# A change to a kernel

A Trainium2 kernel in raw Bass. Each change is traced through the code before it is run; then its result is given, and at the end why.

## The kernel

This version passes the check below. Parts that the changes do not touch are left out, as marked.

~~~python
from contextlib import ExitStack
import concourse.bass as bass
from concourse import mybir
P = 128
F32 = mybir.dt.float32
BF16 = mybir.dt.bfloat16
I32 = mybir.dt.int32
ALU = mybir.AluOpType
ACT = mybir.ActivationFunctionType
AX = mybir.AxisListType.X
DVE = mybir.EngineType.DVE
PE = mybir.EngineType.PE
# ... lines 13 to 26 left out
def gnn(nc, x, src, dst, edge_attr, edge_type, conv_w, attn_l, attn_r, h_bias, gcn_w, gcn_b, cluster,
        eps, ee_w1, ee_b1, ee_w2, ee_b2, w1, b1, g1, be1, w2, b2, g2, be2, w3, b3, bn_g, bn_b,
        gamma, beta, w_l, b_l, w_r, out):
    N, D = x.shape
    E = src.shape[0]
    R, H, _, DH = conv_w.shape
    RH = R * H
    K = gcn_w.shape[1]
# ... lines 35 to 37 left out
    NT = -(-N // P)
    NJ = NT // 2
    NTAIL = N - (NT - 1) * P
    NPAD = NT * P
    LB, LT = 4, 125
    T = LB * LT
    IT = T // 10
# ... lines 45 to 50 left out
    NB = 20
    NS = T // NB
    HB_ = H * NB
    assert NS * NB == T and R * RW * 2 + 4096 <= 8256
    PAD_DST = 8000.0
# ... lines 56 to 62 stand in the diff
            return ctx.enter_context(nc.sbuf_tensor(name, shape, dt))
        def sem(name):
            return ctx.enter_context(nc.semaphore(name))
        PS = ctx.enter_context(nc.psum_tensor("PS", [P, 8, 512], F32))
        X = sb("X", [P, NT, D])
        SUMS = sb("SUMS", [P, 5, AW])
        SL = sb("SL", [P, 10, D])
        OHB = sb("OHB", [P, 1280])
        AL = sb("AL", [P, 2048])
        BG = sb("BG", [P, 15872])
        DREL = sb("DREL", [P, T + 5])
# ... lines 74 to 79 stand in the diff
        EPSC = sb("EPSC", [P, 1])
        W1A = sb("W1A", [ED + 1, D])
# ... lines 82 to 91 left out
        DG = sb("DG", [P, NT])
        COL = sb("COL", [P, 16])
# ... lines 94 to 96 left out
        QC = sb("QC", [LT, 4, LB])
        QI = sb("QI", [LT, 2, LB], I32)
        ONES = sb("ONES", [P, P])
        ACC, HS = SUMS[:, 0:3, :], SUMS[:, 3:5, :]
        AG = SUMS[:, 1:3, :]
        DEG = SUMS[:, 0, :]
        B2C, B1C, CSUM, CB2, SC2 = COL[:, 0:2], COL[:, 2:4], COL[:, 4:6], COL[:, 6:8], COL[:, 8:9]
        ACF = ACC.rearrange("p a n -> p (a n)")
        HSF = HS.rearrange("p a n -> p (a n)")
        SLF = SL[:, :, :].rearrange("p a n -> p (a n)")
        WALL = ACF[:, 0:4096].rearrange("p (c n) -> p c n", c=2)
        ATT = ACF[:, 4096:8192].rearrange("p (i n) -> p i n", i=2)
# ... lines 109 to 111 left out
        RELQ = HSF[0:LT, 6304:6560].bitcast(BF16)
# ... lines 113 to 115 left out
        DF, SF = (SLF[0:LT, 1536 + 512 * i:2048 + 512 * i] for i in range(2))
# ... lines 117 to 125 left out
        FS, MX, GX = (HSF[0:HB_, 128 + P * i:256 + P * i] for i in range(3))
        ARG, EXS = HSF[0:HB_, 512:513 + P], HSF[0:HB_, 704:705 + P]
# ... lines 128 to 133 stand in the diff
        RB = SA[:, 6144:6784].bitcast(BF16).rearrange("p (h e) -> p h e", h=2)
        QR = SA[0:1, 6784:6784 + T].bitcast(I32)
# ... lines 136 to 140 left out
        HTR = BG[:, 15360:15872].rearrange("p (i c n) -> p i c n", i=2, c=2)
        CSR = AL[:, D:2 * D].rearrange("p (c n) -> p c n", c=2)
# ... lines 143 to 145 left out
        Y = AL[:, 960:960 + NT * K].rearrange("p (t k) -> p t k", k=K)
        HM = [BG[:, 15104:15616], AL[:, 1260:1772], BG[:, 15616:15872]]
        Z = AL[:, 1260:1260 + NT * K].rearrange("p (t k) -> p t k", k=K)
        ZM = AL[:, 1560:1560 + NT]
# ... lines 150 to 158 left out
        HIN = OHB[:, 0:512].rearrange("p (i c n) -> p i c n", i=2, c=2)
        H2R = OHB[:, 512:1024].rearrange("p (i n) -> p i n", i=2)
# ... lines 161 to 167 stand in the diff
            if name not in S:
# ... lines 169 to 177 stand in the diff
        PS_CARRY = PS[0:HB_, 5, 0:2]
        PS_EX = PS[:, 6, 0:HB_]
        PS_RESC = PS[:, 6, 128:131]
# ... lines 181 to 187 stand in the diff
            ins.then_inc(s(name), 1)
            eng.wait_ge(s(name), value)
        def pairs(eng, step=None, per=0):
# ... lines 191 to 207 left out
        def bc(ap, shape):
            return ap.broadcast_to(shape)
        def rows(d, t):
            return d[bass.ds(t * P, P), :]
        block = ctx.enter_context(nc.Block())
        @block.sync
        def _(sp):
            def load(dst_ap, src_ap, name):
                sp.dma_start(dst_ap, src_ap).then_inc(s(name), 16)
            def row(ap, n):
                return ap.partition_broadcast(n)
            sp.wait_ge(s("edge_pads"), 4)
# ... lines 220 to 233 left out
            sp.wait_ge(s("x_tail_zero"), 1)
            load(X[0:NTAIL, NT - 1, :], x[(NT - 1) * P:N, :], "x_in")
# ... lines 236 to 243 stand in the diff
                load(EW2[:, :, :], ee_w2.rearrange("(c p) n -> p c n", p=P), "small_in")
# ... lines 245 to 250 left out
                for c in range(2):
# ... lines 252 to 258 stand in the diff
            sp.wait_ge(s("rel_out"), 16)
            with sp.Fori(0, IT) as u:
# ... lines 261 to 267 stand in the diff
            for t, a in ((BR[0], b1), (B3R, b3), (GNR, bn_g), (BNR, bn_b)):
                load(t, row(a, P), "mlp_in")
            ea_even = edge_attr[0:EFULL * P, :].rearrange("(v q p) f -> p v q f", q=2, p=P)
            def edge_rows(par, u, last):
                sp.wait_ge(s("ea_used"), IT * par + u + 1)
# ... lines 273 to 279 left out
            sp.wait_ge(s("f0_done"), NT)
# ... lines 281 to 283 left out
            for q in range(NT // 5):
                sp.wait_ge(s("n2_hr"), 5 * q + 5)
# ... lines 286 to 291 left out
            sp.wait_ge(s("agg_ps"), 3 * T + 20)
            load(BR[1], row(b2, P), "mlp_late")
            load(W3S, w3.rearrange("(c p) n -> p c n", p=P), "mlp_late")
            for j in pairs(sp):
                for i in range(2):
                    sp.wait_ge(s(f"h2r_free{i}"), j + 1)
                    load(H2R[:, i, :], rows(h2_d, 2 * j + i), f"h2r_in{i}")
            for i in range(2):
                sp.wait_ge(s(f"m_y{i}"), NJ)
            for w, a in ((0, w_l), (1, w_r)):
# ... lines 302 to 311 stand in the diff
                load(out[5 * q * P:(5 * q + n) * P, :].rearrange("(t p) d -> p t d", p=P), X[:, 5 * q:5 * q + n, :], "out")
            load(out[(NT - 1) * P:N, :], X[0:NTAIL, NT - 1, :], "out")
            sp.wait_ge(s("out"), 16 * (NT // 5 + 1))
            for i in range(2):
                sp.wait_ge(s(f"stage_out{i}"), 16 * NJ)
            sp.wait_ge(s("y_out"), 16)
        @block.gpsimd
        def _(pool):
            step = Steps(pool, s("pool_steps"))
            step(pool.memset(IDENT[:, :], 0.0))
            pool.affine_select(out=IDENT[:, :], in_=IDENT[:, :], compare_op=ALU.not_equal, fill=1.0, base=0,
                               pattern=[[-1, P]], channel_multiplier=1).then_inc(s("const_ready"), 1)
            pool.iota(IOTA[:, :], pattern=[[1, P]], base=0, channel_multiplier=0,
                      allow_small_or_imprecise_dtypes=True).then_inc(s("const_ready"), 1)
            pool.iota(IOTP[:, :], pattern=[[P, 2]], base=0, channel_multiplier=1,
                      allow_small_or_imprecise_dtypes=True).then_inc(s("const_ready"), 1)
            def gather(g, table, width):
                for t in range(T):
                    if t % 5 == 0:
                        pool.wait_ge(s("agg_ps"), T * (g - 1) + t + 5)
                    pool.indirect_dma_start(
                        SLOTS[t // 10 % 2][:, t % 10, 0:width], None, table,
                        bass.IndirectOffsetOnAxis(ap=IDXS[:, t:t + 1], axis=0),
                    ).then_inc(gath[t // 5 % 4], 16)
            def gather_feat(table):
                for t in range(T):
                    if t % 5 == 0 and t >= 3 * NB:
                        pool.wait_ge(s("agg_ps"), t - 3 * NB + 5 + 20)
# ... lines 340 to 345 left out
            step(pool.affine_select(out=SEL[:, 0, :], in_=SEL[:, 0, :], compare_op=ALU.not_equal, fill=1.0, base=NB,
                                    pattern=[[-NB, P]], channel_multiplier=1))
            for c in range(2):
                v = SEL[:, 1 + c, :].rearrange("p (h n) -> p h n", h=2)
# ... lines 350 to 357 stand in the diff
            pool.wait_ge(s("y_out"), 16)
            gather(2, y_d, K)
            pool.wait_ge(s("h2_out0"), 16)
            pool.wait_ge(s("h2_out1"), 16)
# ... lines 362 to 373 stand in the diff
            def rstd(l):
# ... lines 375 to 411 left out
            def soft_take(b):
                act.wait_ge(s("ex_ps"), b + 1)
                act.activation(EXT[:, b % 2, :, 1:H + 1].rearrange("p k h -> p h k"),
                               PS_EX.rearrange("p (h k) -> p h k", h=H), ACT.Copy).then_inc(s("ex_sb"), 1)
# ... lines 416 to 429 left out
            for c in range(8):
# ... lines 431 to 437 stand in the diff
                with act.Fori(0, IT) as u:
                    n = IT * par + u
                    act.wait_ge(s("ea_used"), n + 2)
                    act.activation(EAT[0:ED, 0:4, :], PS[0:ED, 2, :].rearrange("p (k n) -> p k n", k=4), ACT.Copy)
                    act.activation(EAT[0:ED, 4, :], PS[0:ED, 6, D:D + P], ACT.Copy).then_inc(s("ea_t"), 1)
                    for q in range(3):
# ... lines 444 to 452 stand in the diff
                act.activation(STRS[q // 5][:, (q % 5) * 4 * P:((q % 5) * 4 + n) * P], PS[0:K, q % 4, 0:n * P],
                               ACT.Copy).then_inc(s("g1_st"), 1)
# ... lines 455 to 487 left out
            for i in range(2):
                act.wait_ge(s(f"m_y{i}"), NJ)
# ... lines 490 to 492 left out
            rstd(4)
# ... lines 494 to 512 stand in the diff
            for bank, q in ((4, 0), (5, 2)):
                for b in range(LB):
# ... lines 515 to 520 left out
            def turn_ring(l, t):
                pe.wait_ge(s(f"n{l}_hr"), t + 1)
                if t >= 4:
# ... lines 524 to 530 stand in the diff
                if t >= 2:
# ... lines 532 to 537 left out
                        last.then_inc(s("elr_ps"), 1)
# ... lines 539 to 545 stand in the diff
                    last = pe.matmul(PS[:, 4 + q, :], HT[:, c, t * P:(t + 1) * P], WALL[:, c, q * 512:(q + 1) * 512],
                                     start=(c == 0), stop=(c == 1))
                last.then_inc(s("tab_ps"), 1)
            def er_half(u, h, qs):
                pe.wait_ge(s("oht_ready"), 2 * u + h + 3)
                pe.wait_ge(s("er_done"), 2 * u + h + 1)
                for k in range(5):
                    o = PS[:, h, k * 3 * RH:(k + 1) * 3 * RH]
                    q = qs[5 * h + k]
                    pe.matmul(o, OHT[:, h, 0, k * P:(k + 1) * P], ERB[:, bass.ds(q, 3 * RH)], start=True, stop=False)
# ... lines 556 to 562 stand in the diff
                if halves * 4 * NT <= n * 2 * IT:
                    u, h = halves // 2, halves % 2
                    if h == 0:
                        _, qs = nc.values_load_multi_w_load_instructions(
                            QR[:, 10 * u:10 * u + 10], engines=[PE], min_val=0, max_val=(NT - 1) * 3 * RH,
                            skip_runtime_bounds_check_because="clamped to the last node tile when it was computed")
# ... lines 569 to 574 stand in the diff
            def soft_ends(b):
# ... lines 576 to 594 left out
            def gat_sum(b, k):
                n = NB * b + k
                bank = AGG_BANKS[n % 4]
# ... lines 598 to 602 left out
                pe.wait_ge(s("added"), n + 7)
                pe.matmul(PS[0:H + 1, bank, 0:P], EXT[:, b % 2, k, :], OH[:, k % 10, :], start=True, stop=True)
# ... lines 605 to 615 stand in the diff
                    if b + 1 < NS and k in SOFT_PE:
                        SOFT_PE[k](b + 1)
                    gat_sum(b, k)
            def edge_sums(g, par=None, beside=None):
# ... lines 620 to 627 left out
                def agg(w, b, k):
                    u = 2 * w + b
                    n = T * (g - 1) + 10 * u + k
                    bank = sum_bank(g, 10 * b + k)
# ... lines 632 to 685 left out
                step_pair(IL - 1, True)
# ... lines 687 to 693 stand in the diff
                n = min(512, AW - 512 * c)
# ... lines 695 to 703 left out
            for t in range(NT + 2):
                if t < NT:
                    turn_ring(1, t)
                if t >= 2:
                    v = t - 2
                    pe.wait_ge(s("n1_ht"), v + 1)
# ... lines 710 to 731 stand in the diff
                        pe.wait_ge(s("g1_st"), q - 3)
# ... lines 733 to 747 left out
            pe.wait_ge(s("added"), 3 * T + 10)
# ... lines 749 to 806 left out
            for w in range(2):
# ... lines 808 to 831 stand in the diff
                    pe.wait_ge(s("o_ready"), t - 7)
# ... lines 833 to 837 left out
        def _(dve):
            step = Steps(dve, s("dve_steps"))
            tt, ts, stt, cp = dve.tensor_tensor, dve.tensor_scalar, dve.scalar_tensor_tensor, dve.tensor_copy
            for t, v in ((DI, int(PAD_DST)), (SI, 0), (TI, 0)):
                dve.memset(t, v).then_inc(s("edge_pads"), 1)
            dve.memset(D80[:, NS - 1, :], int(PAD_DST)).then_inc(s("edge_pads"), 1)
            dve.memset(X[:, NT - 1, :], 0.0).then_inc(s("x_tail_zero"), 1)
# ... lines 845 to 847 left out
            v3 = lambda a: a.rearrange("t (b e) -> t b e", b=LB)
# ... lines 849 to 854 left out
            step(ts(QI[:, 1, :], QI[:, 0, :], 7, 7, ALU.logical_shift_right, ALU.logical_shift_left))
# ... lines 856 to 863 stand in the diff
            cp(IDXS[:, :], PS[:, 1, 0:T]).then_inc(s("idx_ready"), 1)
# ... lines 865 to 892 left out
            def norm_scale(l):
                dve.engine_nop().then_inc(s("norm_stats"), 1)
# ... lines 895 to 898 left out
# ... lines 899 to 906 stand in the diff
                    step(dve.tensor_reduce(AW_[:, c, a * RH:(a + 1) * RH],
# ... lines 908 to 914 stand in the diff
# ... lines 915 to 918 left out
            for q in range(4):
# ... lines 920 to 922 left out
                cp(ELS[:, 8 * q:8 * q + n, :], v[:, :, 0, :]).then_inc(s("elr_done"), 1)
# ... lines 924 to 930 stand in the diff
            step(dve.memset(er3[:, NT:NT + 1, :, :], 0.0))
            for a in range(3):
                step(cp(er3[:, 0:NT, a, :], er1))
# ... lines 934 to 940 stand in the diff
# ... lines 941 to 960 left out
            with dve.Fori(0, IT - 1) as u:
                step.enter(u, 2)
# ... lines 963 to 982 stand in the diff
                step(tt(ET.rearrange("p (h k) -> p k h", h=H), RING[:, b % 3, :, D:RW],
                        AL[:, H * NB * b:H * NB * (b + 1)].rearrange("p (k h) -> p k h", h=H), ALU.add))
                stt(out=ET, in0=ET, scalar=0.2, in1=ET, op0=ALU.mult, op1=ALU.max).then_inc(s("e_in"), 1)
# ... lines 986 to 1020 left out
            dve.sem_inc(s("added"), 10)
            SOFT_DVE = {0: soft_in, 3: soft_local, 6: soft_rows, 9: soft_shift}
            for b in range(NS):
                _, base = nc.values_load_multi_w_load_instructions(
                    BASE[:, NB * b:NB * (b + 1)], engines=[DVE], min_val=0, max_val=N,
                    skip_runtime_bounds_check_because="clamped to N when it was computed")
                for k in range(NB):
# ... lines 1028 to 1030 left out
                    if b > 0 and k == 0:
                        dve.wait_ge(s("ex_ps"), b + 1)
                        dve.wait_ge(s("added"), n + 10)
# ... lines 1034 to 1037 left out
                    dve.wait_ge(s("agg_ps"), n + 21)
# ... lines 1039 to 1045 stand in the diff
            dve.wait_ge(s("added"), T + 10)
            def edge_adds(g, par=None, beside=None):
                def one_hot(u, h):
                    k = slice(5 * (h % 2), 5 * (h % 2) + 5)
                    mine(dve, tt(OH[:, k, :], bc(IOTA[:, :].unsqueeze(1), [P, 5, P]),
                                 bc(DREL[:, bass.ds(10 * u + 5 * h, 5)].unsqueeze(2), [P, 5, P]), ALU.is_equal),
                         "oh_ready", oh_count(g, u, h))
                def add(base, bank, part, first, planes, o):
                    a = SUMS[0:part, first:first + planes, bass.ds(base, P)]
                    v = PS[0:part, bank, o:o + planes * P].rearrange("p (a n) -> p a n", a=planes)
                    return tt(a, a, v, ALU.add)
                def step_pair(w, beside=()):
                    for b in range(2):
                        u = 2 * w + b
                        one_hot(u, 1)
                        _, base = nc.values_load_multi_w_load_instructions(
                            BASE[:, bass.ds(10 * u, 10)], engines=[DVE], min_val=0, max_val=N,
                            skip_runtime_bounds_check_because="clamped to N when it was computed")
                        for k in range(10):
                            n = T * (g - 1) + 10 * u + k
                            bank = sum_bank(g, 10 * b + k)
                            hid = par is not None and k % 2 == par
                            dve.wait_ge(s("agg_ps"), n + 21)
                            dve.wait_ge(s("added"), n + 10)
                            if g == 2:
                                last = add(base[k], bank, K, 1, 1, 0)
                                if hid:
                                    last = add(base[k], bank, P, 3, 2, D)
                            else:
                                last = add(base[k], bank, P, 1, 4 if hid else 2, 0)
                            last.then_inc(s("added"), 1)
                            if (b, k) in beside:
                                beside[b, k](w)
                            if k == 6:
                                one_hot(u, 2)
                one_hot(0, 0)
                if beside:
                    with dve.Fori(0, NJ) as w:
                        step_pair(w, beside)
# ... lines 1085 to 1093 stand in the diff
                if t < NT:
# ... lines 1095 to 1108 left out
            for t in range(NT):
# ... lines 1110 to 1138 stand in the diff
                    tt(X[:, t, :], X[:, t, :], PS[:, 4 + t % 4, 0:D], ALU.add).then_inc(s("g1_done"), 1)
# ... lines 1140 to 1217 left out
            with dve.Fori(0, NJ - 1) as j:
                step.enter(j, 4 * 3 + 2 * 7 + 2)
                dense_pair(j, True)
                step.leave(NJ - 1)
# ... lines 1222 to 1253 stand in the diff
                    tt(v[:, 1:3], v[:, 1:3], bc(v[:, 0:1], [P, 2, 5 * P]), ALU.mult).then_inc(s("o_mean"), 1)
                if q >= 1:
                    for t in range(5 * q - 5, 5 * q):
                        dve.wait_ge(s("o_ps"), t + 1)
                        tt(X[:, t, :], X[:, t, :], PS[:, t % 8, 0:D], ALU.add).then_inc(s("o_ready"), 1)
# ... lines 1259 to 1282 left out
~~~

## The check

Each version is built for the chip and then run in the instruction-level simulator with its race detector on. The run must end, and the outputs must be finite and agree with the reference within bounds. A version can fail by a data race, a semaphore race, a deadlock, NaN or inf, wrong values, a read of memory that it has not written, or a refusal by the build. The simulator fills memory that was never written with NaN and refuses most reads of bytes that still belong to an earlier tile.

## Change 1, to the kernel above

~~~diff
--- before.py
+++ after.py
@@ -56,7 +56,9 @@
     feat_d = nc.dram_tensor("feat_d", (NPAD, R * RW), F32).ap()
     y_d = nc.dram_tensor("y_d", (NPAD, K), F32).ap()
     h2_d = nc.dram_tensor("h2_d", (NPAD, D), F32).ap()
-    h3_d = nc.dram_tensor("h3_d", (NPAD, D), F32).ap()
+    AD = 512 + NPAD
+    TR = T - 1
+    a_d = nc.dram_tensor("a_d", (NPAD, AD), BF16).ap()
     rel_d = nc.dram_tensor("rel_d", (T * P,), BF16).ap()
     with ExitStack() as ctx:
         def sb(name, shape, dt=F32):
@@ -74,6 +76,7 @@
         IDXST = sb("IDXST", [P, T], I32)
         IDXS = sb("IDXS", [P, T], I32)
         BASE = sb("BASE", [1, T], I32)
+        VAL = sb("VAL", [P, T], BF16)
         IDENT = sb("IDENT", [P, P])
         IOTA = sb("IOTA", [P, P])
         IOTP = sb("IOTP", [P, 2])
@@ -128,6 +131,12 @@
         SFR, SBR, KF4, KB4 = (HSF[0:1, 896 + 128 * i:896 + 128 * i + H * (NB + 1)] for i in range(4))
         CFB = HSF[0:1, 1408:1408 + 2 * HB_].rearrange("o (i n) -> o i n", i=2)
         RDN = HSF[:, 1600:1600 + NT * H].rearrange("p (t h) -> p t h", h=H)
+        KEY, MULT = HSF[:, 1760:1760 + T], HSF[:, 2260:2260 + T]
+        ZRO = HSF[:, 2816:2816 + AD // 4].bitcast(BF16)
+        TCOL = HSF[:, 4000:4000 + T]
+        IDXA = HSF[:, 4500:4500 + T].bitcast(I32)
+        SAME = HSF[:, 5000:5128].bitcast(BF16).rearrange("p (i n) -> p i n", i=2)
+        BROW = OHB[0:1, 320:320 + T]
         RING = BG[:, 0:3 * NB * RW].rearrange("p (i k n) -> p i k n", i=3, k=NB)
         HT = BG[:, 0:2 * NPAD].rearrange("p (c n) -> p c n", c=2)
         SA = BG[:, 2 * NPAD:15872]
@@ -161,7 +170,13 @@
         WRAW = HSF[:, 0:1024].rearrange("p (w o n) -> p w o n", w=2, o=2)
         WLR = HSF[:, 1024:2048].rearrange("p (w c n) -> p w c n", w=2, c=2)
         HALL = BG[:, 0:NT * D].rearrange("p (t n) -> p t n", n=D)
-        HR3 = AL[:, 0:2 * D].rearrange("p (i n) -> p i n", i=2)
+        HIMID = BG[:, 7680:15360].bitcast(BF16).rearrange("p (t a n) -> p t a n", t=NT, a=2)
+        LO = HSF[:, 2816:2816 + NT * D // 2].bitcast(BF16).rearrange("p (t n) -> p t n", t=NT)
+        REST = OHB[:, :].rearrange("p (t n) -> p t n", t=5)
+        VB = OHB[:, 0:1024].rearrange("p (c n) -> p c n", c=2)
+        AR = [(SLF[:, 512 * k:512 * k + 512] if k < 5 else AL[:, 512 * k - 2560:512 * k - 2048]).bitcast(BF16)
+              for k in range(7)]
+        GROUPS = [(1024 * g, min(1024, AD - 1024 * g)) for g in range(-(-AD // 1024))]
         GMR, BTR, BLR = (HSF[:, 2048 + D * i:2048 + D * (i + 1)] for i in range(3))
         S = {}
         def s(name):
@@ -169,9 +184,16 @@
                 S[name] = sem(name)
             return S[name]
         AGG_BANKS = [0, 1, 3, 7]
-        SAGE_BANKS = [0, 1, 6, 7]
         gath = [sem(f"gathered{k}") for k in range(4)]
         rows_in = [sem(f"rows_in{k}") for k in range(3)]
+        PE_MARKS = {n: i + 1 for i, n in enumerate((
+            "cw_ps", "base_ps", "f0_den", "n1_ps", "cb2_ps", "f1_tp", "w3_ps"))}
+        DVE_MARKS = {n: i + 1 for i, n in enumerate((
+            "relq_ready", "prep_ready", "aw_ready", "er_parts", "er_all", "base_row",
+            "gat_start", "adj_ready", "dg_in", "y_ready", "edge_start", "z_shift",
+            "z_soft"))}
+        landed = [s(n) for n in ("rb_in0", "rb_in1", "stage_out0", "stage_out1", "h2r_in0", "h2r_in1", "ea_in")]
+        before = [16 * IT] * 2 + [16 * NJ] * 4 + [2 * 16 * 2 * IT]
         PS_E = PS[0:HB_, 2, 0:P]
         PS_IOTA = PS[:, 2, P:2 * P]
         PS_FIRST, PS_LAST = (PS[0:1, 4, i * H * (NB + 1):(i + 1) * H * (NB + 1)] for i in range(2))
@@ -181,7 +203,7 @@
         def gathered(eng, g, w, b, h):
             eng.wait_ge(gath[2 * b + h], 5 * 16 * (IL * (g - 2) + w + 1))
         def sum_bank(g, t):
-            return (SAGE_BANKS if g == 4 else AGG_BANKS)[t % 4]
+            return AGG_BANKS[t % 4]
         def oh_count(g, u, h):
             return (2 * IT + 1) * (g - 1) + 2 * u + h + 1
         def mine(eng, ins, name, value):
@@ -236,8 +258,8 @@
             for c in range(2):
                 load(WALL[:, c, :].rearrange("p (r d) -> p r d", r=RH),
                      conv_w.rearrange("r h i d -> i (r h) d")[c * P:(c + 1) * P], "conv_in")
-            load(ATT[:, 0, :], row(attn_l.rearrange("r h d -> (r h d)"), P), "attn_in")
-            load(ATT[:, 1, :], row(attn_r.rearrange("r h d -> (r h d)"), P), "attn_in")
+            load(ATT[:, 0, :], row(attn_l.rearrange("r h d -> (r h d)"), P), "conv_in")
+            load(ATT[:, 1, :], row(attn_r.rearrange("r h d -> (r h d)"), P), "conv_in")
             with nc.allow_non_contiguous_dma(reason="small weight columns"):
                 load(W1A[0:ED, :], ee_w1, "small_in")
                 load(W1A[ED:ED + 1, :], ee_b1.rearrange("(o n) -> o n", o=1), "small_in")
@@ -252,7 +274,7 @@
                     load(ZR[:, 0, c * K:(c + 1) * K], cluster.rearrange("k (c p) -> c p k", p=P)[c], "small_in")
                 for i, a in enumerate((g1, be1, g2, be2)):
                     load(COL8[:, i, :], a.rearrange("(c p) -> p c", p=P), "small_in")
-            sp.wait_ge(s("relq_ready"), 1)
+            sp.wait_ge(s("dve_mark"), DVE_MARKS["relq_ready"])
             load(rel_d.rearrange("(b t e) -> t b e", b=LB, e=P), RELQ.rearrange("t (b e) -> t b e", b=LB), "rel_out")
             sp.wait_ge(s("n0_tp"), NT)
             load(HB, row(h_bias, P), "hb_in")
@@ -261,7 +283,11 @@
                 for h in range(2):
                     sp.wait_ge(s("oht_ready"), 2 * u + h + 1)
                     load(RB[:, h, :], rel_d[bass.ds((10 * u + 5 * h) * P, 5 * P)].partition_broadcast(P), f"rb_in{h}")
-            sp.wait_ge(s("y_ready"), 1)
+            sp.wait_ge(s("zero_ready"), 1)
+            for t in range(NT):
+                sp.wait_ge(s("agg_ps"), 20 + 15 * t)
+                load(rows(a_d, t).rearrange("p (a n) -> p a n", a=2), bc(ZRO.unsqueeze(1), [P, 2, AD // 2]), "a_zero")
+            sp.wait_ge(s("dve_mark"), DVE_MARKS["y_ready"])
             load(y_d.rearrange("(t p) k -> p t k", p=P), Y, "y_out")
             load(W1S, w1.rearrange("(c p) n -> p c n", p=P), "mlp_in")
             load(W2S, w2.rearrange("(c p) n -> p c n", p=P), "mlp_in")
@@ -302,10 +328,13 @@
                 load(WRAW[:, w, :, :], a.rearrange("(o p) n -> p o n", p=P), "l3_in")
             for t, a in ((GMR, gamma), (BTR, beta), (BLR, b_l)):
                 load(t, row(a, P), "l3_in")
-            for q in range(NT // 5):
-                sp.wait_ge(s("h3_rows"), q + 1)
-                load(h3_d[5 * q * P:5 * (q + 1) * P, :].rearrange("(t p) d -> p t d", p=P), HALL[:, 5 * q:5 * q + 5, :],
-                     "h3_out")
+            sp.wait_ge(s("a_set"), 16 * TR)
+            for g, (c0, w) in enumerate(GROUPS):
+                for t in range(NT):
+                    n = NT * g + t
+                    if n >= len(AR):
+                        sp.wait_ge(s("a_used"), n - len(AR) + 1)
+                    sp.dma_start(AR[n % len(AR)][:, 0:w], a_d[t * P:(t + 1) * P, c0:c0 + w])                        .then_inc(landed[n % len(AR)], 16)
             for q in range(NT // 5):
                 sp.wait_ge(s("o_ready"), 5 * q + 5)
                 n = 5 if q < NT // 5 - 1 else 4
@@ -350,8 +379,10 @@
                 step(pool.affine_select(out=v, in_=v, compare_op=ALU.not_equal, fill=1.0, base=-2 * NB * c,
                                         pattern=[[-NB, 2], [0, DH]], channel_multiplier=1))
             pool.memset(EXT, 1.0).then_inc(s("sel_ready"), 1)
+            pool.wait_ge(s("dve_mark"), DVE_MARKS["er_all"])
+            step(pool.iota(TCOL, pattern=[[1, T]], base=0, channel_multiplier=0, allow_small_or_imprecise_dtypes=True))
+            pool.memset(ZRO, 0.0).then_inc(s("zero_ready"), 1)
             pool.wait_ge(s("idx_ready"), 2)
-            pool.wait_ge(s("er_all"), 1)
             for i in range(2):
                 pool.wait_ge(s(f"stage_out{i}"), 16 * NJ)
             gather_feat(feat_d.rearrange("n (r d) -> (n r) d", r=R))
@@ -362,12 +393,17 @@
             pool.wait_ge(s("h2_out2"), 16 * (NT // 5 - 2))
             pool.wait_ge(s("n2_tp"), NT)
             gather(3, h2_d, D)
+            pool.wait_ge(s("a_zero"), 16 * NT)
+            pool.wait_ge(s("dve_mark"), DVE_MARKS["adj_ready"])
+            for t in range(TR):
+                pool.indirect_dma_start(
+                    a_d.rearrange("n (w o) -> (n w) o", o=1), bass.IndirectOffsetOnAxis(ap=IDXST[:, t:t + 1], axis=0),
+                    VAL[:, t:t + 1], None,
+                ).then_inc(s("a_set"), 16)
             for i in range(2):
                 pool.wait_ge(s(f"m_y{i}"), NJ)
                 pool.wait_ge(s(f"m_hin{i}"), NJ)
             pool.memset(AG, 0.0).then_inc(s("acc_zero"), 1)
-            pool.wait_ge(s("h3_out"), 16 * (NT // 5))
-            gather(4, h3_d, D)
         @block.scalar
         def _(act):
             step = Steps(act, s("act_steps"))
@@ -431,7 +467,7 @@
                 act.wait_ge(s("deg_ps"), c + 1)
                 n = min(512, AW - 512 * c)
                 act.activation(DEG[:, 512 * c:512 * c + n], PS[:, 4 + c % 4, 0:n], ACT.Copy).then_inc(s("deg_sb"), 1)
-            act.wait_ge(s("dg_in"), 1)
+            act.wait_ge(s("dve_mark"), DVE_MARKS["dg_in"])
             act.activation(DG[:, :], DG[:, :], ACT.Sqrt, bias=1.0).then_inc(s("dg_sqrt"), 1)
             norm_ring(1)
             def edge_hidden(par):
@@ -444,9 +480,9 @@
                         act.wait_ge(s("hid_ps"), 3 * n + q + 1)
                         act.activation(HM[q], PS[:, 4 + q, 0:512 if q < 2 else D], ACT.Relu).then_inc(s("hid_ready"), 1)
             edge_hidden(0)
-            act.wait_ge(s("z_shift"), 1)
+            act.wait_ge(s("dve_mark"), DVE_MARKS["z_shift"])
             act.activation(Z, Z, ACT.Exp).then_inc(s("z_exp"), 1)
-            act.wait_ge(s("z_soft"), 1)
+            act.wait_ge(s("dve_mark"), DVE_MARKS["z_soft"])
             for q in range(-(-NT // 4)):
                 n = min(4, NT - 4 * q)
                 act.wait_ge(s("g1_tp"), q + 1)
@@ -494,19 +530,33 @@
             for t in range(NT):
                 act.activation(HALL[:, t, :], HALL[:, t, :], ACT.Identity, scale=RS[:, t:t + 1],
                                bias=NBI[:, t:t + 1]).then_inc(s("n3_z"), 1)
-            act.wait_ge(s("h3_rows"), NT // 5)
-            with act.Fori(0, NJ) as j:
-                for i in range(2):
-                    t = 2 * j + i
-                    act.wait_ge(s("n3_tp"), t + 1)
-                    act.activation(HR3[:, i, :], HALL[:, bass.ds(t, 1), :], ACT.Copy).then_inc(s("n3_hr"), 1)
+            def split_cast(q, part, name, n):
+                act.wait_ge(s(name), n)
+                v = slice(5 * q, 5 * q + 5)
+                act.activation(LO[:, v, :] if part == 2 else HIMID[:, v, part, :], HALL[:, v, :] if part == 0 else REST,
+                               ACT.Copy).then_inc(s("split"), 1)
+            def self_columns(t):
+                act.wait_ge(s("n3_tp"), t + 1)
+                if t >= 2:
+                    act.wait_ge(s("n3_ps"), t - 1)
+                act.activation(HTR[:, t % 2, :, :].rearrange("p c n -> p (c n)"), PS[:, 4 + t % 2, 0:D],
+                               ACT.Copy).then_inc(s("n3_ht"), 1)
+            split_cast(0, 0, "h3_rows", 1)
+            split_cast(0, 1, "rest", 1)
+            split_cast(0, 2, "rest", 2)
+            for t in range(NT):
+                self_columns(t)
+                q = t // 5 + 1
+                if q < NT // 5 and t % 5 < 3:
+                    k = t % 5
+                    split_cast(q, k, "rest" if k else "h3_rows", 2 * q + k if k else q + 1)
         @block.tensor
         def _(pe):
             def turn(out_ap, in_ap, k):
                 return pe.transpose(out_ap, in_ap, IDENT[0:k, 0:k])
             pe.sem_inc(s("agg_ps"), 20)
             pe.wait_ge(s("const_ready"), 3)
-            pe.wait_ge(s("prep_ready"), 1)
+            pe.wait_ge(s("dve_mark"), DVE_MARKS["prep_ready"])
             for bank, a in enumerate((RELF, SF, STF, TF)):
                 for b in range(LB):
                     last = turn(PS[:, bank, b * LT:(b + 1) * LT], a[:, b * P:(b + 1) * P], LT)
@@ -524,7 +574,7 @@
                     pe.wait_ge(s(f"n{l}_ht"), t - 3)
                 turn(PS[:, t % 4, 0:P], ring(l, t)[:, 0:P], P)
                 turn(PS[:, t % 4, P:D], ring(l, t)[:, P:D], P).then_inc(s(f"n{l}_tp"), 1)
-            pe.wait_ge(s("aw_ready"), 1)
+            pe.wait_ge(s("dve_mark"), DVE_MARKS["aw_ready"])
             for t in range(NT + 2):
                 if t < NT:
                     turn_ring(0, t)
@@ -539,7 +589,7 @@
             pe.wait_ge(s("elr_done"), 2 * 4)
             for c in range(2):
                 last = pe.matmul(PS[:, 6, 0:K], CSR[:, c, :], GW[:, c, :], start=(c == 0), stop=(c == 1))
-            last.then_inc(s("cw_ps"), 1)
+            last.then_inc(s("pe_mark"), 1)
             def table_part(t, q):
                 pe.wait_ge(s("tab_free"), 4 * t + q + 1)
                 for c in range(2):
@@ -556,7 +606,7 @@
                     last = pe.matmul(o, OHT[:, h, 1, k * P:(k + 1) * P], ERB[:, bass.ds(q + 3 * RH, 3 * RH)],
                                      start=False, stop=True)
                 last.then_inc(s("er_ps"), 1)
-            pe.wait_ge(s("er_parts"), 1)
+            pe.wait_ge(s("dve_mark"), DVE_MARKS["er_parts"])
             halves = 0
             for n in range(4 * NT):
                 table_part(n // 4, n % 4)
@@ -569,6 +619,8 @@
                     er_half(u, h, qs)
                     halves += 1
             assert halves == 2 * IT
+            pe.wait_ge(s("dve_mark"), DVE_MARKS["base_row"])
+            pe.matmul(PS[:, 3, 0:T], ONES[0:1, :], BROW, start=True, stop=True).then_inc(s("pe_mark"), 1)
             def soft_turn(b):
                 pe.wait_ge(s("e_in"), b + 1)
                 turn(PS_E, ET, P).then_inc(s("e_ps"), 1)
@@ -605,11 +657,11 @@
                 for c in range(2):
                     last = pe.matmul(PS[:, bank, (c + 1) * P:(c + 2) * P], RING[:, b % 3, k, c * P:(c + 1) * P],
                                      OH[:, k % 10, :], start=True, stop=True)
-                last.then_inc(s("agg_ps"), 1)
+                turn(PS[:, bank, 3 * P:4 * P], bc(KEY[:, n:n + 1], [P, P]), P).then_inc(s("agg_ps"), 1)
             pe.wait_ge(s("sel_ready"), 1)
             for part in (soft_turn, soft_ends, soft_carry, soft_back):
                 part(0)
-            pe.wait_ge(s("gat_start"), 1)
+            pe.wait_ge(s("dve_mark"), DVE_MARKS["gat_start"])
             SOFT_PE = {2: soft_turn, 5: soft_ends, 8: soft_carry, 15: soft_back}
             for b in range(NS):
                 for k in range(NB):
@@ -687,7 +739,7 @@
             pe.wait_ge(s("added"), T + 10)
             for t in range(NT):
                 last = turn(PS[:, 2, (H + 1) * t:(H + 1) * (t + 1)], SUMS[0:H + 1, 0, t * P:(t + 1) * P], H + 1)
-            last.then_inc(s("f0_den"), 1)
+            last.then_inc(s("pe_mark"), 1)
             for c in range(8):
                 if c >= 4:
                     pe.wait_ge(s("deg_sb"), c - 3)
@@ -710,22 +762,22 @@
                     for c in range(2):
                         last = pe.matmul(PS[:, 4, v * K:(v + 1) * K], HT[:, c, v * P:(v + 1) * P], GW[:, c, :],
                                          start=(c == 0), stop=(c == 1))
-            last.then_inc(s("n1_ps"), 1)
+            last.then_inc(s("pe_mark"), 1)
             pe.sem_inc(s("ea_used"), 1)
             pe.wait_ge(s("b1_relu"), 1)
             for f in range(2):
                 for c in range(2):
                     last = pe.matmul(PS[:, 6, f:f + 1], EW2[:, c, f * P:(f + 1) * P], B1C[:, c:c + 1],
                                      start=(c == 0), stop=(c == 1))
-            last.then_inc(s("cb2_ps"), 1)
-            pe.wait_ge(s("edge_start"), 1)
+            last.then_inc(s("pe_mark"), 1)
+            pe.wait_ge(s("dve_mark"), DVE_MARKS["edge_start"])
             edge_sums(2, par=0)
             pe.wait_ge(s("added"), 2 * T + 10)
             for t in range(NT):
                 last = turn(PS[:, 0, t * K:(t + 1) * K], ACC[0:K, 1, t * P:(t + 1) * P], K)
-            last.then_inc(s("f1_tp"), 1)
+            last.then_inc(s("pe_mark"), 1)
             NQ = -(-NT // 4)
-            pe.wait_ge(s("z_soft"), 1)
+            pe.wait_ge(s("dve_mark"), DVE_MARKS["z_soft"])
             for q in range(NQ + 1):
                 if q < NQ:
                     if q >= 4:
@@ -808,24 +860,49 @@
                 for c in range(2):
                     for o in range(2):
                         last = turn(PS[:, 2 + w, (2 * c + o) * P:(2 * c + o + 1) * P], WRAW[:, w, o, c * P:(c + 1) * P], P)
-            last.then_inc(s("w3_ps"), 1)
-            pe.sem_inc(s("n3_tp"), 2)
+            last.then_inc(s("pe_mark"), 1)
             pe.wait_ge(s("w3_sb"), 2)
-            def self_turn(j):
-                for i in range(2):
-                    pe.wait_ge(s("n3_hr"), 2 * j + i + 1)
-                    pe.nop(nofuse=True)
-                    turn(PS[:, 2 + i, 0:P], HR3[:, i, 0:P], P)
-                    turn(PS[:, 2 + i, P:D], HR3[:, i, P:D], P).then_inc(s("n3_tp"), 1)
-            def self_product(j):
-                for i in range(2):
-                    pe.wait_ge(s("n3_ht"), 2 * j + i + 1)
-                    pe.wait_ge(s("n3_done"), 2 * j + i + 1)
+            def self_turn(t):
+                pe.wait_ge(s("h3_rows"), t // 5 + 1)
+                if t >= 2:
+                    pe.wait_ge(s("n3_ht"), t - 1)
+                for c in range(2):
+                    last = turn(PS[:, 4 + t % 2, c * P:(c + 1) * P], HALL[:, t, c * P:(c + 1) * P], P)
+                last.then_inc(s("n3_tp"), 1)
+            def self_product(t):
+                pe.wait_ge(s("n3_ht"), t + 1)
+                if t >= 2:
+                    pe.wait_ge(s("n3_done"), t - 1)
+                for c in range(2):
+                    last = pe.matmul(PS[:, 6 + t % 2, 0:D], HTR[:, t % 2, c, :], WLR[:, 1, c, :],
+                                     start=(c == 0), stop=(c == 1))
+                last.then_inc(s("n3_ps"), 1)
+            def adjacent(g, t):
+                n, w = NT * g + t, GROUPS[g][1]
+                slot = AR[n % len(AR)]
+                if g == 0 and t % 5 == 0:
+                    pe.wait_ge(s("split"), 3 * (t // 5) + 3)
+                if g >= 1 and t == 0:
+                    pe.wait_ge(s("d_free"), g - 1)
+                    pe.wait_ge(s("n3_done"), NT)
+                k = n % len(AR)
+                pe.wait_ge(landed[k], before[k] + 16 * (n // len(AR) + 1))
+                for part in range(3):
                     for c in range(2):
-                        last = pe.matmul(PS[:, 4 + i, 0:D], HTR[:, i, c, :], WLR[:, 1, c, :],
-                                         start=(c == 0), stop=(c == 1))
-                    last.then_inc(s("n3_ps"), 1)
-            edge_sums(4, beside={(0, 3): self_turn, (0, 8): self_product})
+                        lhs = LO[:, t, c * P:(c + 1) * P] if part == 2 else HIMID[:, t, part, c * P:(c + 1) * P]
+                        for o in range(0, w, 512):
+                            m = min(512, w - o)
+                            last = pe.matmul(PS[:, 4 * (g % 2) + 2 * c + o // 512, 0:m], lhs, slot[:, o:o + m],
+                                             start=(t == 0 and part == 0), stop=(t == NT - 1 and part == 2))
+                last.then_inc(s("a_used"), 1)
+            for t in range(NT):
+                self_turn(t)
+                adjacent(0, t)
+                self_product(t)
+            for g in range(1, len(GROUPS)):
+                for t in range(NT):
+                    adjacent(g, t)
+            pe.wait_ge(s("d_free"), len(GROUPS))
             for t in range(NT):
                 pe.wait_ge(s("o_mean"), t // 5 + 1)
                 if t >= 8:
@@ -856,8 +933,8 @@
             step(cp(QC[:, 1, :], QI[:, 1, :]))
             step(ts(QC[:, 2, :], QC[:, 1, :], 3.0 * RH / P, None, ALU.mult))
             step(tt(v3(RELF), v3(DF), bc(QC[:, 0, :].unsqueeze(2), [LT, LB, P]), ALU.subtract))
-            tt(v3(RELQ), v3(DF), bc(QC[:, 1, :].unsqueeze(2), [LT, LB, P]), ALU.subtract).then_inc(s("relq_ready"), 1)
-            dve.engine_nop().then_inc(s("prep_ready"), 1)
+            tt(v3(RELQ), v3(DF), bc(QC[:, 1, :].unsqueeze(2), [LT, LB, P]), ALU.subtract).then_inc(s("dve_mark"), 1)
+            dve.engine_nop().then_inc(s("dve_mark"), 1)
             dve.wait_ge(s("prep_t"), 1)
             dve.wait_ge(s("const_ready"), 3)
             cp(IDXST[:, :], PS[:, 2, 0:T]).then_inc(s("idx_ready"), 1)
@@ -899,8 +976,8 @@
             dve.wait_ge(s("x_in"), 32)
             row_stats()
             norm_scale(0)
-            dve.wait_ge(s("conv_in"), 32)
-            dve.wait_ge(s("attn_in"), 32)
+            dve.wait_ge(s("conv_in"), 64)
+            dve.wait_ge(s("conv_in"), 64)
             for c in range(2):
                 for a in range(2):
                     step(tt(HT[:, 0, 0:R * D], WALL[:, c, :], ATT[:, a, :], ALU.mult))
@@ -908,7 +985,7 @@
                                            HT[:, 0, 0:R * D].rearrange("p (r d) -> p r d", d=DH), AX, ALU.add))
             dve.wait_ge(s("small_in"), 16 * 15)
             step(dve.tensor_reduce(CSUM, ZR[:, 0, 0:2 * K].rearrange("p (c k) -> p c k", c=2), AX, ALU.add))
-            cp(CSR, bc(CSUM.unsqueeze(2), [P, 2, P])).then_inc(s("aw_ready"), 1)
+            cp(CSR, bc(CSUM.unsqueeze(2), [P, 2, P])).then_inc(s("dve_mark"), 1)
             def take_turned(l, t):
                 dve.wait_ge(s(f"n{l}_tp"), t + 1)
                 cp(HT[:, :, t * P:(t + 1) * P], PS[:, t % 4, 0:D].rearrange("p (c n) -> p c n", c=2))\
@@ -924,7 +1001,7 @@
                 cp(ER.rearrange("p (t r) -> p t r", r=RH)[:, 8 * q:8 * q + n, :], v[:, :, 1, :])\
                     .then_inc(s("elr_done"), 1)
             dve.wait_ge(s("elr_done"), 2 * 4)
-            dve.wait_ge(s("cw_ps"), 1)
+            dve.wait_ge(s("pe_mark"), PE_MARKS["cw_ps"])
             cp(CW[:, :], PS[:, 6, 0:K]).then_inc(s("tab_free"), 4)
             er3 = ERB.rearrange("p (t a r) -> p t a r", a=3, r=RH)
             er1 = ER.rearrange("p (t r) -> p t r", r=RH)
@@ -934,7 +1011,7 @@
                 if a < 2:
                     step(tt(er1, er1, er3[:, 0:NT, a, :], ALU.subtract))
             step(cp(PS[:, 2, 0:2], IOTP[:, :]))
-            dve.engine_nop().then_inc(s("er_parts"), 1)
+            dve.engine_nop().then_inc(s("dve_mark"), 1)
             dve.sem_inc(s("oht_ready"), 2)
             dve.sem_inc(s("er_done"), 2)
             def dst_one_hot(u, h):
@@ -963,20 +1040,30 @@
                 er_step(u, True)
                 step.leave(IT - 1)
             er_step(IT - 1, False)
-            dve.engine_nop().then_inc(s("er_all"), 1)
+            dve.engine_nop().then_inc(s("dve_mark"), 1)
             dve.wait_ge(s("dst_in"), 16 * 3 * H)
             step(dve.memset(CONT, 0.0))
             step(tt(CONT[:, :, 1:P], D80[:, :, 1:P], D80[:, :, 0:P - 1], ALU.is_equal))
             ts(CONT, CONT, BIG, -BIG, ALU.mult, ALU.add).then_inc(s("cont_ready"), 1)
             dve.wait_ge(s("cont_ready"), 1)
             dve.wait_ge(s("hb_in"), 16)
+            cp(BROW, BASE[:, :]).then_inc(s("dve_mark"), 1)
+            step(stt(out=KEY, in0=IDXS[:, :], scalar=4096.0, in1=DREL[:, 0:T], op0=ALU.mult, op1=ALU.add))
             step(tt(X[:, :, :], X[:, :, :], bc(HB.unsqueeze(1), [P, NT, D]), ALU.add))
+            dve.wait_ge(s("pe_mark"), PE_MARKS["base_ps"])
+            step(tt(MULT, PS[:, 3, 0:T], DREL[:, 0:T], ALU.add))
+            step(ts(MULT, MULT, float(N), 512.0, ALU.min, ALU.add))
+            dve.wait_ge(s("zero_ready"), 1)
+            step(tt(TCOL, TCOL, MULT, ALU.subtract))
+            step(stt(out=TCOL, in0=DREL[:, 0:T], scalar=0.0, in1=TCOL, op0=ALU.is_equal, op1=ALU.mult))
+            step(tt(MULT, MULT, TCOL, ALU.add))
+            step(stt(out=IDXA, in0=IDXS[:, :], scalar=float(AD), in1=MULT, op0=ALU.mult, op1=ALU.add))
             dve.wait_ge(s("tab_free"), 4 * NT + 4)
             step(dve.memset(PS[:, 0:2, 0:P], 0.0))
             step(dve.memset(PS[:, 3:8:4, 0:P], 0.0))
             step(dve.memset(PS[0:1, 4, 0:2 * H * (NB + 1)], -BIG))
-            cp(PS_IOTA, IOTA[:, :]).then_inc(s("gat_start"), 1)
-            dve.wait_ge(s("gat_start"), 1)
+            cp(PS_IOTA, IOTA[:, :]).then_inc(s("dve_mark"), 1)
+            dve.wait_ge(s("dve_mark"), DVE_MARKS["gat_start"])
             h3 = lambda a: a.rearrange("o (h k) -> o h k", h=H)
             def soft_in(b):
                 dve.wait_ge(rows_in[b % 3], 16 * NB * (b // 3 + 1))
@@ -1039,7 +1126,8 @@
                     a = SUMS[:, 0:3, bass.ds(base[k], P)]
                     add = tt(a, a, PS[:, AGG_BANKS[n % 4], 0:3 * P].rearrange("p (a n) -> p a n", a=3), ALU.add)
                     add._wait_ge(s("added"), n + 10)
-                    add.then_inc(s("added"), 1)
+                    ts(SAME[:, n % 2, :], PS[:, AGG_BANKS[n % 4], 3 * P:4 * P], KEY[:, n:n + 1], 0.0, ALU.is_equal, ALU.add,
+                       accum_out=MULT[:, n:n + 1]).then_inc(s("added"), 1)
                     if k % 10 == 6 and n // 5 + 1 < T // 5:
                         gat_one_hot(n // 5 + 1)
             dve.sem_inc(s("oh_ready"), 1)
@@ -1085,9 +1173,11 @@
                 with dve.Fori(NJ if beside else 0, IL) as w:
                     step_pair(w)
                 dve.wait_ge(s("added"), T * g + 10)
-            dve.wait_ge(s("f0_den"), 1)
+            step(cp(VAL[:, :], MULT))
+            cp(IDXST[:, :], IDXA).then_inc(s("dve_mark"), 1)
+            dve.wait_ge(s("pe_mark"), PE_MARKS["f0_den"])
             den = PS[:, 2, 0:NT * (H + 1)].rearrange("p (t c) -> p t c", t=NT)
-            cp(DG[:, :], den[:, :, 0]).then_inc(s("dg_in"), 1)
+            cp(DG[:, :], den[:, :, 0]).then_inc(s("dve_mark"), 1)
             step(ts(RDN, den[:, :, 1:H + 1], 1e-30, None, ALU.max))
             step(dve.reciprocal(RDN, RDN))
             for t in range(NT + 1):
@@ -1110,29 +1200,30 @@
                 take_turned(1, t)
                 tt(X[:, t, :], X[:, t, :], SL[:, t % 10, :], ALU.add).then_inc(s("n1_used"), 1)
             dve.wait_ge(s("n1_used"), NT)
-            dve.wait_ge(s("n1_ps"), 1)
+            dve.wait_ge(s("pe_mark"), PE_MARKS["n1_ps"])
             step(tt(Y, PS[:, 4, 0:NT * K].rearrange("p (t k) -> p t k", k=K), bc(CW[:, :].unsqueeze(1), [P, NT, K]),
                     ALU.add))
-            tt(Y, Y, bc(DG[:, :].unsqueeze(2), [P, NT, K]), ALU.mult).then_inc(s("y_ready"), 1)
-            dve.wait_ge(s("y_ready"), 1)
+            tt(Y, Y, bc(DG[:, :].unsqueeze(2), [P, NT, K]), ALU.mult).then_inc(s("dve_mark"), 1)
+            dve.wait_ge(s("dve_mark"), DVE_MARKS["y_ready"])
             step(dve.memset(ACC[0:K, 1, :], 0.0))
+            dve.wait_ge(s("a_zero"), 16 * NT)
             step(dve.memset(HS, 0.0))
             step(dve.memset(EAT[ED:ED + 1, :], 1.0))
-            dve.wait_ge(s("cb2_ps"), 1)
+            dve.wait_ge(s("pe_mark"), PE_MARKS["cb2_ps"])
             step(tt(CB2, PS[:, 6, 0:2], B2C, ALU.add))
             step(ts(SC2, SC2, 2.0, None, ALU.add))
-            dve.sem_inc(s("edge_start"), 1)
+            dve.sem_inc(s("dve_mark"), 1)
             edge_adds(2, par=0)
-            dve.wait_ge(s("f1_tp"), 1)
+            dve.wait_ge(s("pe_mark"), PE_MARKS["f1_tp"])
             step(tt(Z, PS[:, 0, 0:NT * K].rearrange("p (t k) -> p t k", k=K), Y, ALU.add))
             step(tt(Z, Z, bc(DG[:, :].unsqueeze(2), [P, NT, K]), ALU.mult))
             step(tt(Z, Z, bc(GB[:, :].unsqueeze(1), [P, NT, K]), ALU.add))
             step(dve.tensor_reduce(ZM, Z, AX, ALU.max))
-            tt(Z, Z, bc(ZM.unsqueeze(2), [P, NT, K]), ALU.subtract).then_inc(s("z_shift"), 1)
+            tt(Z, Z, bc(ZM.unsqueeze(2), [P, NT, K]), ALU.subtract).then_inc(s("dve_mark"), 1)
             dve.wait_ge(s("z_exp"), 1)
             step(dve.tensor_reduce(ZM, Z, AX, ALU.add))
             step(dve.reciprocal(ZM, ZM))
-            tt(Z, Z, bc(ZM.unsqueeze(2), [P, NT, K]), ALU.mult).then_inc(s("z_soft"), 1)
+            tt(Z, Z, bc(ZM.unsqueeze(2), [P, NT, K]), ALU.mult).then_inc(s("dve_mark"), 1)
             for t in range(NT + 1):
                 if t < NT:
                     dve.wait_ge(s("g1_mm"), t + 1)
@@ -1222,32 +1313,61 @@
             dense_pair(NJ - 1, False)
             row_stats()
             norm_scale(3)
-            dve.wait_ge(s("w3_ps"), 1)
+            dve.wait_ge(s("pe_mark"), PE_MARKS["w3_ps"])
             for w in range(2):
                 cp(WLR[:, w, :, :].rearrange("p c n -> p (c n)"), PS[:, 2 + w, :]).then_inc(s("w3_sb"), 1)
             row_stats(HALL, "n3_in")
             norm_scale(4)
-            for q in range(NT // 5):
+            def h3_rows(q):
                 dve.wait_ge(s("n3_z"), 5 * q + 5)
                 v = HALL[:, 5 * q:5 * q + 5, :]
                 step(tt(v, v, bc(GMR.unsqueeze(1), [P, 5, D]), ALU.mult))
                 step(tt(v, v, bc(BTR.unsqueeze(1), [P, 5, D]), ALU.add))
                 mine(dve, ts(v, v, 0.0, None, ALU.max), "h3_rows", q + 1)
+            def split_rest(q, part):
+                v = slice(5 * q, 5 * q + 5)
+                dve.wait_ge(s("split"), 3 * q + part)
+                if part == 1:
+                    mine(dve, tt(REST, HALL[:, v, :], HIMID[:, v, 0, :], ALU.subtract), "rest", 2 * q + 1)
+                else:
+                    mine(dve, tt(REST, REST, HIMID[:, v, 1, :], ALU.subtract), "rest", 2 * q + 2)
+            def self_add(t):
+                dve.wait_ge(s("n3_ps"), t + 1)
+                mine(dve, tt(X[:, t, :], X[:, t, :], PS[:, 6 + t % 2, 0:D], ALU.add), "n3_done", t + 1)
+                step(tt(X[:, t, :], X[:, t, :], BLR, ALU.add))
+            h3_rows(0)
+            h3_rows(1)
+            split_rest(0, 1)
+            split_rest(0, 2)
+            for q in range(NT // 5):
+                for k in range(5):
+                    self_add(5 * q + k)
+                    if k == 0 and q + 2 < NT // 5:
+                        h3_rows(q + 2)
+                    if k in (1, 2) and q + 1 < NT // 5:
+                        split_rest(q + 1, k)
             dve.wait_ge(s("acc_zero"), 2)
-            dve.sem_inc(s("n3_done"), 2)
-            def self_columns(j):
-                for i in range(2):
-                    t = 2 * j + i
-                    dve.wait_ge(s("n3_tp"), t + 3)
-                    mine(dve, cp(HTR[:, i, :, :], PS[:, 2 + i, 0:D].rearrange("p (c n) -> p c n", c=2)), "n3_ht", t + 1)
-            def self_add(j):
-                for i in range(2):
-                    t = 2 * j + i
-                    dve.wait_ge(s("n3_ps"), t + 1)
-                    xt = X[:, bass.ds(t, 1), :].rearrange("p a d -> p (a d)")
-                    mine(dve, tt(xt, xt, PS[:, 4 + i, 0:D], ALU.add), "n3_done", t + 3)
-                    mine(dve, tt(xt, xt, BLR, ALU.add), "n3_x", t + 1)
-            edge_adds(4, beside={(0, 5): self_columns, (1, 2): self_add})
+            dve.wait_ge(s("split"), 3 * NT // 5)
+            for g, (c0, w) in enumerate(GROUPS):
+                dve.wait_ge(s("a_used"), NT * (g + 1))
+                v = PS[:, 4 * (g % 2):4 * (g % 2) + 4, :].rearrange("p (c a) n -> p c (a n)", c=2)
+                if g == 0:
+                    step(cp(VB, v[:, :, 0:512]))
+                    step(tt(AG[:, :, 0:512], AG[:, :, 0:512], v[:, :, 512:1024], ALU.add))
+                    dve.engine_nop().then_inc(s("d_free"), 1)
+                    for b in range(NS):
+                        _, base = nc.values_load_multi_w_load_instructions(
+                            BASE[:, NB * b:NB * (b + 1)], engines=[DVE], min_val=0, max_val=N,
+                            skip_runtime_bounds_check_because="clamped to N when it was computed")
+                        for k in range(NB):
+                            n = NB * b + k
+                            if n < TR:
+                                a = AG[:, :, bass.ds(base[k], 1)]
+                                step(tt(a, a, VB[:, :, n:n + 1], ALU.add))
+                else:
+                    a = AG[:, :, c0 - 512:c0 - 512 + w]
+                    step(tt(a, a, v[:, :, 0:w], ALU.add))
+                    dve.engine_nop().then_inc(s("d_free"), 1)
             for q in range(NT // 5 + 1):
                 if q < NT // 5:
                     v = ACC[:, :, 5 * q * P:5 * (q + 1) * P]
~~~

### Trace

1. Hunks in order.
- `h3_d` gives way to `AD`, `TR`, `a_d` (DRAM, BF16). `VAL` is a new SBUF tensor.
- New views are `KEY`, `MULT`, `ZRO`, `TCOL`, `IDXA`, `SAME` in HSF and `BROW` in OHB. Layer 3 adds `HIMID`, `LO`, `REST`, `VB`, `AR`, `GROUPS`.
- Single-use semaphores become `pe_mark` and `dve_mark`. `landed`/`before` reuse old DMA semaphores.
- SP: `attn_in` becomes `conv_in`; zero stores to `a_d`; `AR` loads.
- Pool: `TCOL`, `ZRO`, the scatter; `gather(4)` goes.
- ACT: `split_cast`, `self_columns`.
- PE: `BROW` matmul into bank 3, KEY transpose in the GAT sums, dense adjacency product.
- DVE: index arithmetic, multiplicity count, split, group adds.

2. Sizes. `HALL` ends where `HIMID` starts: NT·256 = 7680 gives NT = 30, NPAD = 3840, AD = 4352. `GROUPS` is four of 1024 and one of 256. `ZRO` has 1088 words = 2176 BF16, and 2·2176 = 4352. `ZRO` spans 2816:3904, below `TCOL` at 4000; `SAME` has 256 BF16 = 2·128. `LO` runs 2816:6656, above `BLR`, which ends at 2816. `HIMID` ends at 15360, where `HTR` begins. `AR` takes 5·512 = 2560 words of SL and AL 0:1024. The printed new views of one layer do not collide, `VB` over `REST` aside. The complete SBUF total cannot be formed; `VAL` adds 1000 bytes.

3. Can shared marks be met by the wrong increment? DVE order is relq 1, prep 2, aw 3, er_parts 4, er_all 5, base_row 6, gat_start 7, adj_ready 8, dg_in 9, y_ready 10, edge_start 11, z_shift 12, z_soft 13, matching the tuple. VectorE is strict FIFO. The one sequencer increment, `dve.sem_inc(s("dve_mark"), 1)`, follows `dve.wait_ge(... "y_ready")` and `step`ped work. PE order cw, base, f0, n1, cb2, f1, w3 also matches; its increments ride matmuls, which the Trainium skill says complete in program order.

4. `conv_in` receives two WALL loads and two ATT loads: 64. DVE waits for 64, so no partial count is used in printed lines.

5. `BROW`: DVE copies BASE and marks 6; PE runs `pe.matmul(PS[:, 3, 0:T], ONES[0:1, :], BROW` and marks 2; DVE waits for that before `MULT`. T = 500 fits one bank. Table parts use banks 4 to 7 and er halves 0 and 1, so bank 3 is free. Is there a cycle? PE's table loop waits for `tab_free`, while DVE has finished its er steps; the er_step body is left out, yet nothing printed holds PE back.

6. Index values. The largest KEY is 3839·4096 + 127 ≈ 15.72 million, and the largest `IDXA` 3839·4352 + 4351 ≈ 16.71 million; both are below 2^24 = 16.78 million, so fp32 arithmetic is exact. For DREL = 0 the column is t; otherwise it is 512 + dst. A destination shared by tiles t and t+1 is the base of t+1, so it gets its own column there and cannot overwrite tile t. Pads go to 512 + min(…, N), inside a row when N < 3840, which the zeroed tail tile suggests.

7. Duplicate edges inside a tile. `ts(SAME..., KEY[:, n:n+1], 0.0, ALU.is_equal, ALU.add, accum_out=...)` gives each copy the same count, so whichever equal write lands is right. Counts up to 128 are exact in BF16. Pad writes may repeat one address across DMAs with unequal counts, but that column (N) is no output column. Could the detector call those writes a race? They are unordered scatters to `a_d`; how data-dependent addresses are judged is not visible. This stays a risk.

8. GAT bank use. Columns 384:512 complete the 512-column bank. `agg_ps` moves to the transpose, PE's last write; `added` moves to `ts`, DVE's last read. Reuse waits `added >= n + 7`, so n−4 has been read. SAME reuse is covered by `add._wait_ge(s("added"), n + 10)`.

9. Zero stores: t = 29 waits `agg_ps` 455, inside GAT's 520. `HS` is cleared only after `a_zero` 480. Pool scatters after `a_zero` and adj_ready. IDXST is overwritten after `added` T+10, so the feature gather no longer needs it. SP waits `a_set` 16·499 before any `AR` load.

10. `AR` ring of 7: load n waits `a_used` n−6, so use n−7 is finished. `before` is 16·50 for `rb_in`, 16·15 for stage and h2r; the `ea_in` count 3200 rests on left-out loads. SP's closing wait on `stage_out` is ordered after Pool's earlier wait for the same 240.

11. Layer 3 schedule. Start: DVE does h3_rows 0 and 1, and ACT casts 0, 1, 2 with rests 1 and 2. At t = 0 PE turns into bank 4, waits split 3, multiplies into banks 0–3, then products into bank 6. Middle, t = 5: it needs split 6; ACT issues cast (1,2) after `self_columns(2)`, and DVE's `split_rest(1, 2)` follows `self_add(2)`, needing only PE product 2. No cycle. Last, q = 5 gives split 18 = 3·30//5.

12. REST: DVE rewrites for q+1 only at split 3(q+1)+1, when ACT's earlier reads are complete. VB overlays REST after split 18. Banks 4+t%2 and 6+t%2 are guarded by `n3_ht` t−1 and `n3_done` t−1; HTR by `n3_ps` t−1.

13. Groups: g = 1 needs banks 4–7 and waits `n3_done` 30. g = 2 waits `d_free` 1, g = 3 waits 2, g = 4 waits 3. `start` comes only at t = 0, part 0, one group per bank. DVE reads after `a_used` 30(g+1). The last add covers AG 3584:3840. Pool's AG clear is met by `acc_zero` 2. The column loop covers 0 to 498; omitting tile 499 is right only if it is all padding, and E is not shown.

14. Forecast: no printed line gives a fault. Riskiest are the `a_d` scatter and the AL/HSF overlays with left-out neighbours. The scatter-to-load order is closed by `sp.wait_ge(s("a_set"), 16 * TR)`. A pass is expected; a race on the scatters or an overlay is next most likely.

Verdict before the run: it passes the check (chance of passing: 68 in 100).

### Result

The version failed with a semaphore race.

~~~text
SemaphoreRace: SP (I-360) increments semaphore 111:h2r_in0 from 240 to 256 and is not ordered after DVE (I-33919)'s wait for it >= 240, which can be met by SP (I-335) (incremented it to 240) and also by this update: on hardware the wait may pass after either.
~~~

## Trying a fix

The message says that SP's I-360 raises `h2r_in0` from 240 to 256 without order after DVE's wait for 240, which I-335 is meant to meet. `NJ` = 15 `H2R` loads give 16·15 = 240. Change 1 puts `h2r_in0` into `landed` at index 4, so the `AR` load n = 4 makes the 256. Loads 0 to 6 skip `a_used`; `m_y0`, `m_y1` and `a_set` evidently order SP after neither DVE's last wait nor the landing of I-335. `h2r_in1`, index 5, has the same slip. A repair can order both updates after the increments counted before. An SP wait for 240 on each does so directly and needs no DVE mark. `stage_out0` and `stage_out1` already have Pool's wait for 240, which precedes the scatters behind `a_set`.

~~~diff
--- before.py
+++ after.py
@@ -329,4 +329,6 @@
             for t, a in ((GMR, gamma), (BTR, beta), (BLR, b_l)):
                 load(t, row(a, P), "l3_in")
+            for i in range(2):
+                sp.wait_ge(s(f"h2r_in{i}"), 16 * NJ)
             sp.wait_ge(s("a_set"), 16 * TR)
             for g, (c0, w) in enumerate(GROUPS):
~~~

Each `AR` load on these semaphores is now issued only after all 15 earlier loads have landed, so its increment is ordered after everything that DVE's wait for 240 counted. No deadlock follows, since those loads are already issued and need nothing later. No memory or count changes. What remains is a second fault behind the first: the `a_d` scatters, the `ea_in` total of 3200, or an `AL` or `HSF` overlay with left-out lines. Chance of passing: 72 in 100.

The patched version passed the check.

The run confirms that SP's waits for 240 on `h2r_in0` and `h2r_in1` remove the reported race and that no second fault shows in the simulator; the patched version was not run on a chip. The patch cures the fault. Loads 0 to 3 also stand behind the two waits, which could stand just before loads 4 and 5 instead. The half for `h2r_in1` was not run alone.

## Why change 1 failed

The deciding rule is one of ordering: an increment that a wait for at least a count did not count is safe when it is ordered after that wait, or after the increments that the wait counted. Before the change `h2r_in0` and `h2r_in1` had no printed increment past their last H2R load, so no later one could meet DVE's last wait.

The Trainium skill's DMA page states that with two DMAs in flight on one semaphore, early engine completions of the second can fill the first's count, so DVE could read a stale row. Whether both loads would really be in flight after 499 scatters is not shown by any run.

The trace in hindsight. Step 10 went wrong. It checked `before` as arithmetic, "16·15 for stage and h2r", and beside that looked only at the new stream's own guard, the ring's `a_used`. It asked about an old wait only for `stage_out`, through Pool's. For the two h2r semaphores neither question was put: whether the old waiter was finished, or whether SP knew that the old loads had landed. Step 14's "no printed line gives a fault" carried that gap into the forecast.

Step 3 put the right question, "can shared marks be met by the wrong increment?", but only to `pe_mark` and `dve_mark`.

The printed SP code raised the doubt: in the H2R loop `h2r_free` is waited for at j + 1 before load j, and no printed SP line after the last load waits for its landing or its use by name before `sp.dma_start(AR[n % len(AR)]...`. Step 9's `a_set` does not supply it: Pool issues the scatters before its own `m_y` and `m_hin` waits. SP itself waits for `m_y0` and `m_y1` after the last H2R load; the increments of these stand in left-out lines, and only the message shows that they do not give the order.

The scatter race raised in step 7 was not reported: the patched version leaves those scatters unchanged and passes the simulator, which settles nothing about the chip.

To carry over. When a change reuses a finished DMA semaphore for a later stream, check for each one that the issuing engine is ordered after every old wait on it, or after all the increments which that wait counted, the last included; a correct base count does not show that.
